# Attention output projection: the bias added by the tensor engine, and its result read straight from PSUM by the squaring and gating steps

A Trainium2 kernel in raw Bass, reviewed for correctness before it was run.

## The reference

~~~python
import numpy as np
import jax
import jax.numpy as jnp
def _softmax(x, axis=-1):
    return jax.nn.softmax(x, axis=axis)
def _gelu(x):
    return jax.nn.gelu(x, approximate=True)
def _silu(x):
    return jax.nn.silu(x)
def _sigmoid(x):
    return jax.nn.sigmoid(x)
def _layernorm(x, axis=-1, eps=1e-05):
    m = jnp.mean(x, axis=axis, keepdims=True)
    v = jnp.var(x, axis=axis, keepdims=True)
    return (x - m) / jnp.sqrt(v + eps)
def _scatter_add(tgt, idx, src, axis=0):
    return tgt.at[idx].add(src)
def _segment_sum(src, seg, n):
    return jax.ops.segment_sum(src, seg, n)
kernel_name = 'mk_cond_resid_d1_seqx_r4_1c5ae6'
def setup_inputs(seed: int=0):
    np.random.seed(seed)
    _w = jnp.asarray
    def _rec_inputs():
        import jax
        import jax.numpy as jnp
        _rk = jax.random.key(seed)
        x = -5.13e-06 + 0.01765 * jax.random.normal(jax.random.fold_in(_rk, 1), (128, 64, 256), jnp.float32)
        _lenS = 64 - jax.random.randint(jax.random.fold_in(_rk, 7), (128,), 0, max(1, 64 // 4) + 1, jnp.int32)
        _lenS2 = 64 - jax.random.randint(jax.random.fold_in(_rk, 8), (128,), 0, max(1, 64 // 4) + 1, jnp.int32)
        cond_1024 = 0.0061147 + 1.02565 * jax.random.normal(jax.random.fold_in(_rk, 11), (128, 256), jnp.float32)
        return (x, cond_1024)
    x, cond_1024 = _rec_inputs()
    def _L0_cond_setup():
        import math
        import jax, jax.numpy as jnp
        import numpy as np
        EPS = 1e-07
        MAX_TANH_ARG = 1.0 - 1e-05
        def _norm(x):
            return jnp.sqrt(jnp.sum(x * x, axis=-1, keepdims=True)).clip(EPS)
        def logmap0(x):
            n = _norm(x)
            return jnp.arctanh(jnp.clip(n, EPS, MAX_TANH_ARG)) * x / n
        def expmap0(v):
            n = _norm(v)
            return jnp.tanh(n) * v / n
        def mobius_add(x, y):
            x2 = jnp.sum(x * x, -1, keepdims=True)
            y2 = jnp.sum(y * y, -1, keepdims=True)
            xy = jnp.sum(x * y, -1, keepdims=True)
            num = (1 + 2 * xy + y2) * x + (1 - x2) * y
            den = (1 + 2 * xy + x2 * y2).clip(EPS)
            return num / den
        def plin(x, w, b):
            return expmap0(logmap0(x) @ w + b)
        def layer_norm(x, eps=1e-06):
            m = x.mean(-1, keepdims=True)
            v = ((x - m) ** 2).mean(-1, keepdims=True)
            return (x - m) / jnp.sqrt(v + eps)
        def _beta(a, b):
            return math.exp(math.lgamma(a) + math.lgamma(b) - math.lgamma(a + b))
        D, H, FF = (256, 16, 1024)
        HD = D // H
        BETA_N = _beta(D / 2, 0.5)
        BETA_H = _beta(HD / 2, 0.5)
        def _to_heads(p):
            B, S, _ = p.shape
            t = logmap0(p).reshape(B, S, H, HD) * (BETA_H / BETA_N)
            return expmap0(jnp.transpose(t, (0, 2, 1, 3)))
        def _from_heads(ph):
            B, _, S, _ = ph.shape
            t = logmap0(ph) * (BETA_N / BETA_H)
            t = jnp.transpose(t, (0, 2, 1, 3)).reshape(B, S, D)
            return expmap0(t)
        key = jax.random.key(seed)
        ks = jax.random.split(key, 20)
        B, S = (4, 256)
        x = expmap0(0.02 * jax.random.normal(ks[0], (B, S, D), jnp.float32))
        t_emb = jax.random.normal(ks[1], (B, 1, D), jnp.float32)
        g = lambda k, sh: 0.02 * jax.random.normal(k, sh, jnp.float32)
        return {'x': x, 't_emb': t_emb, 'w_q': g(ks[2], (D, D)), 'b_q': jnp.zeros((D,), jnp.float32), 'w_k': g(ks[3], (D, D)), 'b_k': jnp.zeros((D,), jnp.float32), 'w_v': g(ks[4], (D, D)), 'b_v': jnp.zeros((D,), jnp.float32), 'w_o': g(ks[5], (D, D)), 'b_o': jnp.zeros((D,), jnp.float32), 'w_f1': g(ks[6], (D, FF)), 'b_f1': jnp.zeros((FF,), jnp.float32), 'w_f2': g(ks[7], (FF, D)), 'b_f2': jnp.zeros((D,), jnp.float32), 'w_ada': g(ks[8], (D, 6 * D)), 'b_ada': jnp.zeros((6 * D,), jnp.float32)}
    _L0_cond_all = _L0_cond_setup()
    _L0_cond_in = {k: v for k, v in _L0_cond_all.items() if k in ('w_q', 'b_q', 'w_k', 'b_k', 'w_v', 'b_v', 'w_o', 'b_o', 'w_f1', 'b_f1', 'w_f2', 'b_f2', 'w_ada', 'b_ada')}
    del _L0_cond_all
    return {'x': x, 'cond_1024': cond_1024, 'L0_cond_w_q': _L0_cond_in['w_q'], 'L0_cond_b_q': _L0_cond_in['b_q'], 'L0_cond_w_k': _L0_cond_in['w_k'], 'L0_cond_b_k': _L0_cond_in['b_k'], 'L0_cond_w_v': _L0_cond_in['w_v'], 'L0_cond_b_v': _L0_cond_in['b_v'], 'L0_cond_w_o': _L0_cond_in['w_o'], 'L0_cond_b_o': _L0_cond_in['b_o'], 'L0_cond_w_f1': _L0_cond_in['w_f1'], 'L0_cond_b_f1': _L0_cond_in['b_f1'], 'L0_cond_w_f2': _L0_cond_in['w_f2'], 'L0_cond_b_f2': _L0_cond_in['b_f2'], 'L0_cond_w_ada': _L0_cond_in['w_ada'], 'L0_cond_b_ada': _L0_cond_in['b_ada']}
def reference(x, cond_1024, L0_cond_w_q, L0_cond_b_q, L0_cond_w_k, L0_cond_b_k, L0_cond_w_v, L0_cond_b_v, L0_cond_w_o, L0_cond_b_o, L0_cond_w_f1, L0_cond_b_f1, L0_cond_w_f2, L0_cond_b_f2, L0_cond_w_ada, L0_cond_b_ada):
    import jax
    import jax.numpy as jnp
    def _L0_cond_ref(x, t_emb, w_q, b_q, w_k, b_k, w_v, b_v, w_o, b_o, w_f1, b_f1, w_f2, b_f2, w_ada, b_ada):
        import math
        import jax, jax.numpy as jnp
        import numpy as np
        EPS = 1e-07
        MAX_TANH_ARG = 1.0 - 1e-05
        def _norm(x):
            return jnp.sqrt(jnp.sum(x * x, axis=-1, keepdims=True)).clip(EPS)
        def logmap0(x):
            n = _norm(x)
            return jnp.arctanh(jnp.clip(n, EPS, MAX_TANH_ARG)) * x / n
        def expmap0(v):
            n = _norm(v)
            return jnp.tanh(n) * v / n
        def mobius_add(x, y):
            x2 = jnp.sum(x * x, -1, keepdims=True)
            y2 = jnp.sum(y * y, -1, keepdims=True)
            xy = jnp.sum(x * y, -1, keepdims=True)
            num = (1 + 2 * xy + y2) * x + (1 - x2) * y
            den = (1 + 2 * xy + x2 * y2).clip(EPS)
            return num / den
        def plin(x, w, b):
            return expmap0(logmap0(x) @ w + b)
        def layer_norm(x, eps=1e-06):
            m = x.mean(-1, keepdims=True)
            v = ((x - m) ** 2).mean(-1, keepdims=True)
            return (x - m) / jnp.sqrt(v + eps)
        def _beta(a, b):
            return math.exp(math.lgamma(a) + math.lgamma(b) - math.lgamma(a + b))
        D, H, FF = (256, 16, 1024)
        HD = D // H
        BETA_N = _beta(D / 2, 0.5)
        BETA_H = _beta(HD / 2, 0.5)
        def _to_heads(p):
            B, S, _ = p.shape
            t = logmap0(p).reshape(B, S, H, HD) * (BETA_H / BETA_N)
            return expmap0(jnp.transpose(t, (0, 2, 1, 3)))
        def _from_heads(ph):
            B, _, S, _ = ph.shape
            t = logmap0(ph) * (BETA_N / BETA_H)
            t = jnp.transpose(t, (0, 2, 1, 3)).reshape(B, S, D)
            return expmap0(t)
        ada = t_emb @ w_ada + b_ada
        sh_msa, sc_msa, g_msa, sh_mlp, sc_mlp, g_mlp = jnp.split(ada, 6, axis=-1)
        residual = x
        xn = layer_norm(logmap0(x))
        xm = expmap0(xn * (1 + sc_msa) + sh_msa)
        q = _to_heads(plin(xm, w_q, b_q))
        k = _to_heads(plin(xm, w_k, b_k))
        v = _to_heads(plin(xm, w_v, b_v))
        qt, kt, vt = (logmap0(q), logmap0(k), logmap0(v))
        scores = jnp.einsum('bhqd,bhkd->bhqk', qt, kt) / math.sqrt(HD)
        attn = jax.nn.softmax(scores, axis=-1)
        out_h = expmap0(jnp.einsum('bhqk,bhkd->bhqd', attn, vt))
        attn_out = plin(_from_heads(out_h), w_o, b_o)
        attn_t = g_msa * logmap0(attn_out)
        x = mobius_add(residual, expmap0(attn_t))
        residual = x
        xn = layer_norm(logmap0(x))
        xm = expmap0(xn * (1 + sc_mlp) + sh_mlp)
        ff = plin(plin(xm, w_f1, b_f1), w_f2, b_f2)
        ff_t = g_mlp * logmap0(ff)
        return mobius_add(residual, expmap0(ff_t))
    x = x + _L0_cond_ref(x, cond_1024[:, None, :], L0_cond_w_q, L0_cond_b_q, L0_cond_w_k, L0_cond_b_k, L0_cond_w_v, L0_cond_b_v, L0_cond_w_o, L0_cond_b_o, L0_cond_w_f1, L0_cond_b_f1, L0_cond_w_f2, L0_cond_b_f2, L0_cond_w_ada, L0_cond_b_ada)
    return x
_drawn_inputs = setup_inputs
def setup_inputs(seed=0):
    import zlib
    import numpy as np
    out = dict(_drawn_inputs(seed))
    spreads = {'L0_cond_b_q': (0.0, 0.8),
     'L0_cond_b_k': (0.0, 0.8),
     'L0_cond_b_v': (0.0, 0.1),
     'L0_cond_b_o': (0.0, 0.1),
     'L0_cond_b_f1': (0.0, 0.1),
     'L0_cond_b_f2': (0.0, 0.1),
     'L0_cond_b_ada': (0.0, 0.1)}
    factors = {'L0_cond_w_q': 7.81, 'L0_cond_w_k': 6.267}
    for name, (base, spread) in spreads.items():
        noise = np.random.default_rng([zlib.crc32(name.encode()), seed]).standard_normal(out[name].shape)
        drawn = base * np.exp(spread * noise) if base else spread * noise
        out[name] = jnp.asarray(drawn.astype(out[name].dtype))
    for name, factor in factors.items():
        out[name] = (out[name] * factor).astype(out[name].dtype)
    return out
~~~

## The kernel before

This version passed the check below.

Parts that the change does not touch are left out, as marked.

~~~python
import math
from contextlib import ExitStack
import numpy as np
import concourse.bass as bass
from concourse import mybir
F32 = mybir.dt.float32
BF16 = mybir.dt.bfloat16
F16 = mybir.dt.float16
ALU = mybir.AluOpType
ACT = mybir.ActivationFunctionType
AX = mybir.AxisListType
P = 128
EPS = 1e-7
EPS2 = 1e-14
LN_TINY = 1e-18
LN_EPS = 1e-6
MAX_ARG = float(np.float32(1.0 - 1e-5))
AM = 0.5 * math.log((1 + MAX_ARG) / (1 - MAX_ARG))
QK_UP = 64.0
SERIES_BELOW = 0.25
def _beta(a, b):
    return math.exp(math.lgamma(a) + math.lgamma(b) - math.lgamma(a + b))
# ... lines 23 to 26 left out
def build(nc, x, cond, w_q, b_q, w_k, b_k, w_v, b_v, w_o, b_o, w_f1, b_f1, w_f2, b_f2, w_ada, b_ada, out):
    B, S, D = x.shape
    FF = w_f1.shape[1]
    H = 16
    HD = D // H
    C = D // P
    FC = FF // P
    TB = P // S
    T = B // TB
    HALF = T // 2
    RATIO = _beta(HD / 2, 0.5) / _beta(D / 2, 0.5)
    G = H // 2
    VW = HD + 1
    NF = 3 * H + 3
    SCALE = 1.0 / math.sqrt(HD)
    assert TB == 2 and C == 2 and H == 16 and HD == 16
    with ExitStack() as ctx:
        def sb(name, shape, dt=F32):
            return ctx.enter_context(nc.sbuf_tensor(name, shape, dt))
        def ps(name, shape):
            return ctx.enter_context(nc.psum_tensor(name, shape, F32))
        def sem(name):
            return ctx.enter_context(nc.semaphore(name))
        mod_dram = nc.dram_tensor("mod_rows", (B, 3 * D), F32).ap()
        mod2_dram = nc.dram_tensor("mod2_rows", (T // 2, TB, 2, 2 * D), F32).ap()
        gate2_dram = nc.dram_tensor("gate2_rows", (T // 2, TB, 2, D), F32).ap()
# ... lines 53 to 64 left out
        bada = scratch(6 * D)[0:1, :]
        ada = scratch(6 * D)
        condr = scratch(D)
        condT = scratch(D).rearrange("p (c n) -> p c n", c=C)
        b1col = scratch(FC)
        b1row = scratch(P)[0:FC, :]
        wqkv = sb("wqkv", [P, C, 3 * D])
        wo = sb("wo", [P, C, D])
        wff = sb("wff", [P, C, 2 * D])
        OUT_COLS = slice(P, P + D)
        NORM_COLS = slice(0, 4, 3)
        bqkv = sb("bqkv", [P, 3 * D])
        bo = sb("bo", [P, D])
        b2 = sb("b2", [P, D])
        ff_bias = sb("ff_bias", [P, 2 * D], BF16)
        ones16 = sb("ones16", [P, P], BF16)
        not_first = sb("not_first", [P, 2])
        bb = sb("bb", [P, 1])
        ident = sb("ident", [P, P])
        bn = sb("bn", [P, T, 6])
        arrays = sb("arrays", [P, 26, T])
        stats = sb("stats", [P, T, 4])
        mod = sb("mod", [P, 2, 2 * D])
        gate = sb("gate", [P, 2, D])
        lnx = sb("lnx", [P, D])
# ... lines 90 to 178 left out
        gate_in = [sem(f"gate_in{k}") for k in range(2)]
        ln_half = sem("ln_half"); t_ready = sem("t_ready"); t_squared = sem("t_squared")
        rt_ready = sem("rt_ready"); ln_rows = sem("ln_rows"); ct_ready = sem("ct_ready")
        tT_psum = sem("tT_psum"); tT_ready = sem("tT_ready")
        qkv_psum = sem("qkv_psum"); u_ready = sem("u_ready"); u_squared = sem("u_squared")
        heads_summed = sem("heads_summed"); rows_summed = sem("rows_summed"); roots_ready = sem("roots_ready"); rlim_ready = sem("rlim_ready")
        ln_taken = sem("ln_taken"); y0_ready = sem("y0_ready"); newton = sem("newton"); fac_ready = sem("fac_ready");
        qk_ready = sem("qk_ready"); high_ready = sem("high_ready"); low_ready = sem("low_ready"); again_ready = sem("again_ready"); v_ready = sem("v_ready")
        rows_begun = sem("rows_begun"); qkT_in = sem("qkT_in")
        s_psum = sem("s_psum"); p_ready = sem("p_ready")
        attend_begun = sem("attend_begun"); o_psum = sem("o_psum"); rden_ready = sem("rden_ready"); o_ready = sem("o_ready")
        oT_psum = sem("oT_psum"); oT_ready = sem("oT_ready")
        z_psum = sem("z_psum"); z_ready = sem("z_ready"); zg_ready = sem("zg_ready")
        xg_summed = sem("xg_summed"); z_squared = sem("z_squared"); zg_squared = sem("zg_squared")
        stats_kept = sem("stats_kept")
        factors_made = sem("factors_made"); alpha_made = sem("alpha_made"); sums_made = sem("sums_made")
        moment_step = sem("moment_step")
        mod2_in = [sem(f"mod2_in{k}") for k in range(2)]
        gate2_in = [sem(f"gate2_in{k}") for k in range(2)]
        bias_cleared = sem("bias_cleared"); bias_part = sem("bias_part")
        xa_ready = sem("xa_ready"); x1_ready = sem("x1_ready"); ln2_half = sem("ln2_half")
        t2_ready = sem("t2_ready"); t2_squared = sem("t2_squared"); rt2_ready = sem("rt2_ready"); ct2_ready = sem("ct2_ready")
        t2s_ready = sem("t2s_ready"); t2T_psum = sem("t2T_psum"); t2T_ready = sem("t2T_ready")
        ff_psum = sem("ff_psum"); qf_ready = sem("qf_ready"); hh_ready = sem("hh_ready"); rh_ready = sem("rh_ready"); ch_ready = sem("ch_ready")
        ff_ready = sem("ff_ready"); fg_ready = sem("fg_ready")
        ff_squared = sem("ff_squared"); fg_squared = sem("fg_squared"); xf_summed = sem("xf_summed")
        rf_ready = sem("rf_ready"); fin_step = sem("fin_step"); th_ready = sem("th_ready")
        ina_ready = sem("ina_ready"); al2_ready = sem("al2_ready"); be2_ready = sem("be2_ready"); diag_ready = sem("diag_ready")
        be2_half = sem("be2_half"); out_psum = sem("out_psum"); out_ready = sem("out_ready"); out_stored = sem("out_stored"); tail_half = sem("tail_half"); tail_ready = sem("tail_ready")
        (MEAN, VAR, XX, R1, OMX, ALPHA, BETA, MEAN1, R2, XX1, OMX1, W0, W1_, W2_, W3, W4, W5, W6, W7, W8,
         W9, W10, W11, W12, W13, Y1, ZMEAN, ZVAR, COV, AA, AB2, BB) = range(32)
        VAR1 = Y0 = R1
# ... lines 211 to 215 left out
        out_t = out.rearrange("(t b) s d -> (b s) t d", b=TB)
        def bcast(vec, n):
            return vec.rearrange("(a n) -> a n", a=1).broadcast_to([P, n])
        def mod_row(i, b, lo, hi):
# ... lines 220 to 223 left out
        L_A, L_B, L_C, L_D, L_E, L_H, L_L, L_G = 0, 1, 2, 3, 4, 5, 6, 7
        FIRST = 8
        M_A, M_Q, M_B, M_N, M_P, M_D, M_O = 0, 1, 2, 6, 7, 8, 9
        TURN = 8
        GROUP = 4
        TAIL = 3
        FIN_STEPS = 15
# ... lines 231 to 261 left out
        def _(sp):
            sp.dma_start(condr, cond[:, :]).then_inc(cond_in, 16)
            sp.dma_start(wada, w_ada.rearrange("(c p) n -> p c n", p=P)).then_inc(wada_in, 16)
            sp.dma_start(bada, b_ada.rearrange("(a n) -> a n", a=1)).then_inc(bada_in, 16)
            for k in range(8):
                n = T // 8
                sp.dma_start(x_all[:, n * k:n * k + n, :], x_t[:, n * k:n * k + n, :]).then_inc(x_in[k], 16)
            for k, (w, b) in enumerate(((w_q, b_q), (w_k, b_k), (w_v, b_v))):
                sp.dma_start(wqkv[:, :, k * D:k * D + D], w.rearrange("(c p) n -> p c n", p=P)).then_inc(wqkv_in, 16)
                sp.dma_start(bqkv[:, k * D:k * D + D], bcast(b, D)).then_inc(wqkv_in, 16)
            for e in range(2):
                sp.dma_start(wo[:, e, :], w_o.rearrange("(g e d) n -> e g d n", e=2, d=HD)[e]).then_inc(rows_in, 16)
            sp.dma_start(bo[:, :], bcast(b_o, D)).then_inc(rows_in, 16)
            sp.dma_start(b2[:, :], bcast(b_f2, D)).then_inc(rows_in, 16)
            sp.wait_ge(mod_stored, 16)
            def slot(h, off):
                if on(h, off, L_A):
                    i, k = 2 * h + off, off % 2
                    after(sp, t_ready, i - 1)
                    for b in range(TB):
                        sp.dma_start(mod[S * b:S * b + S, k, :], mod_row(i, b, 0, 2 * D)).then_inc(mod_in[k], 16)
                if on(h, off, L_H):
                    i, k = 2 * h + off - L_H, (off - L_H) % 2
                    sp.wait_ge(again_ready, 2 * i + 2)
                    after(sp, s_psum, i)
                    sp.sem_inc(rows_begun, 1)
                    sp.dma_start(qkT[:, :, :, :].rearrange("p a g n -> p (a g) n"),
                                 qk4s[k].rearrange("p a h r d -> p (a h r d)"), transpose=True).then_inc(qkT_in, 16)
                if on(h, off, L_L):
                    i, k = 2 * h + off - L_L, (off - L_L) % 2
                    after(sp, zg_ready, i - 1)
                    for b in range(TB):
                        sp.dma_start(gate[S * b:S * b + S, k, :], mod_row(i, b, 2 * D, 3 * D)).then_inc(gate_in[k], 16)
            run_tiles(sp, slot)
            def slot2(h, off):
                if on2(h, off, M_A):
                    i, k = TURN * h + off - M_A, (off - M_A) % 2
                    after(sp, t2_ready, 2 * (i - 1))
                    for b in range(TB):
                        sp.dma_start(mods2[k][S * b:S * b + S, :, :].rearrange("p j n -> p (j n)"),
                                     pair_row(mod2_dram, i, b)).then_inc(mod2_in[k], 16)
                if on2(h, off, M_Q):
# ... lines 304 to 316 left out
            sp.wait_ge(t_ready, T)
            sp.wait_ge(zg_ready, T)
            sp.wait_ge(u_ready, T)
            sp.wait_ge(o_psum, T)
# ... lines 321 to 323 left out
        def _(pool):
            pool.memset(ident[:, :], 0.0).then_inc(ident_made, 1)
            pool.wait_ge(ident_made, 1)
            pool.affine_select(out=ident[:, :], in_=ident[:, :], compare_op=ALU.not_equal, fill=1.0,
                               base=0, pattern=[[-1, P]], channel_multiplier=1).then_inc(ident_made, 1)
            pool.memset(c_fac[:, 0:2 * H], -0.5 * AM * QK_UP)
            pool.memset(c_fac[:, 2 * H:3 * H], -0.5 * AM / RATIO)
            pool.memset(c_fac[:, 3 * H:3 * H + 2], -0.5 * AM * RATIO * QK_UP)
            pool.memset(c_fac[:, 3 * H + 2:NF], -0.5 * AM)
            pool.memset(c_lim[:, 0:2], RATIO * QK_UP)
            pool.memset(c_lim[:, 2:3], 1.0)
            pool.memset(c_three[:, :], 3.0)
            pool.memset(c_mhalf[:, :], -0.5)
            pool.memset(c_tiny[:, :], LN_TINY).then_inc(consts_made, 1)
            pool.memset(ff_bias[:, :], 0.0).then_inc(bias_cleared, 1)
            pool.memset(ones16[:, :], 1.0).then_inc(bias_cleared, 1)
            pool.wait_ge(consts_made, 1)
            pool.memset(v[:, :, :, :], 1.0).then_inc(ones_set, 1)
            def token_root(i, k):
                pool.wait_ge(t_squared, i + 1)
                after(pool, ct_ready, i - 1)
                pool.tensor_tensor(rt[:, k:k + 1], ss_t[:, k:k + 1], c_mhalf[:, 0:1], ALU.pow).then_inc(rt_ready, 1)
            def head_roots(i):
                pool.wait_ge(y0_ready, i + 1)
                pool.wait_ge(rows_summed, i + 1)
                after(pool, roots_ready, i)
                pool.tensor_tensor(nw[:, 0, :], y0[:, :], y0[:, :], ALU.mult).then_inc(newton, 1)
                pool.wait_ge(newton, 4 * i + 1)
                pool.tensor_tensor(nw[:, 1, :], nw[:, 0, :], hs[:, :], ALU.mult).then_inc(newton, 1)
                pool.wait_ge(newton, 4 * i + 2)
                pool.tensor_tensor(nw[:, 2, :], nw[:, 1, :], c_three[:, :], ALU.subtract).then_inc(newton, 1)
                pool.wait_ge(newton, 4 * i + 3)
                pool.tensor_tensor(nw[:, 3, :], nw[:, 2, :], y0[:, :], ALU.mult).then_inc(newton, 1)
# ... lines 357 to 359 left out
            def scale_v(i, k):
# ... lines 361 to 363 left out
                pool.tensor_tensor(v[:, k, :, 0:HD], u[:, k, 2 * D:3 * D].rearrange("p (h d) -> p h d", d=HD),
                                   fac[:, 2 * H:3 * H].unsqueeze(2).broadcast_to([P, H, HD]), ALU.mult).then_inc(v_ready, 1)
            def low_parts(i, k):
                pool.wait_ge(high_ready, i + 1)
# ... lines 368 to 371 left out
                pool.tensor_tensor(low, qk[:, :].rearrange("p (a h d) -> p a h d", a=2, d=HD), big[:, :, :, 0, :],
                                   ALU.subtract).then_inc(low_ready, 1)
            def keep_stats(i, k):
                pool.wait_ge(z_squared, i + 1)
                pool.wait_ge(zg_squared, i + 1)
                pool.wait_ge(xg_summed, i + 1)
                pool.tensor_copy(stats[:, bass.ds(i, 1), :].rearrange("p a n -> p (a n)"), st[:, k, :]).then_inc(stats_kept, 1)
            def slot(h, off):
                if on(h, off, L_C):
# ... lines 381 to 433 left out
        def _(act):
# ... lines 435 to 442 left out
            act.activation(ada[:, 0:4 * D], p_qkv[:, :], ACT.Copy).then_inc(ada_made, 1)
            act.activation(ada[:, 4 * D:6 * D], p_oz[:, :], ACT.Copy).then_inc(ada_made, 1)
            act.wait_ge(ada_made, 2)
            act.dma_start(mod_dram[:, :], ada[:, 0:3 * D]).then_inc(mod_stored, 16)
# ... lines 447 to 472 left out
            act.activation(wff[:, 0, 3 * P:4 * P], s_bank[2][:, P:2 * P], ACT.Copy, scale=2.0).then_inc(ffw_made, 1)
            act.activation(bias_left[0:3, OUT_COLS], p_oz[0:3, 0:D], ACT.Copy).then_inc(ffw_made, 1)
            act.activation(bias_left[0:3, :].rearrange("p (b n) -> p b n", n=P)[:, NORM_COLS, :],
                           p_oz[0:3, D:2 * D].rearrange("p (b n) -> p b n", n=P), ACT.Copy, scale=2.0).then_inc(ffw_made, 1)
            def high_parts(i, k):
                act.wait_ge(qk_ready, 2 * i + 2)
# ... lines 479 to 489 left out
            def square_u(i, k):
                act.wait_ge(u_ready, i + 1)
                after(act, heads_summed, i)
                act.activation(usq[:, :], u[:, k, :], ACT.Square).then_inc(u_squared, 1)
            def square_t(i, k):
                act.wait_ge(t_ready, i + 1)
                after(act, rt_ready, i - 1)
                after(act, t_squared, i)
                act.activation(junk[:, 0, :], t[:, :], ACT.Square, accum_out=ss_t[:, k:k + 1]).then_inc(t_squared, 1)
            def inverse_norms(i):
                act.wait_ge(rows_summed, i + 1)
                after(act, y0_ready, i)
                act.activation(lnh[:, :], hs[:, :], ACT.Ln, bias=c_tiny[:, 0:1]).then_inc(ln_taken, 1)
                act.wait_ge(ln_taken, i + 1)
                after(act, roots_ready, i)
                act.activation(y0[:, :], lnh[:, :], ACT.Exp, scale=-0.5).then_inc(y0_ready, 1)
            def square_z(i, k):
                act.wait_ge(z_ready, i + 1)
                after(act, stats_kept, i - 1)
                after(act, z_squared, i)
                act.activation(junk[:, 1, :], z[:, :], ACT.Square, accum_out=st[:, k, 0:1]).then_inc(z_squared, 1)
            def square_zg(i, k):
                act.wait_ge(zg_ready, i + 1)
                after(act, zg_squared, i)
                act.activation(junk[:, 2, :], g_all[:, bass.ds(i, 1), :].rearrange("p a d -> p (a d)"),
                               ACT.Square, accum_out=st[:, k, 3:4]).then_inc(zg_squared, 1)
            def exp_scores(i):
                act.wait_ge(s_psum, i + 1)
                after(act, o_psum, i)
                act.activation(pT[:, :, :, :].rearrange("p e g n -> p (e g n)"), p_s[:, :],
                               ACT.Exp, scale=SCALE / (QK_UP * QK_UP)).then_inc(p_ready, 1)
            def slot(h, off):
                if on(h, off, L_D):
# ... lines 523 to 555 left out
            def square_t2(i, j, k):
# ... lines 557 to 559 left out
                after(act, t2_squared, n - 1)
                act.activation(junk2[:, 0, j, :], t2[:, k, j, :], ACT.Square, accum_out=ss2[:, j:j + 1]).then_inc(t2_squared, 1)
            def clip_rows(i, j, k):
                act.wait_ge(ct2_ready, i + 1)
# ... lines 564 to 570 left out
            def square_ff(i, j, q, col):
                n = 2 * i + j
                act.wait_ge(ff_ready, n + 1)
                after(act, ff_squared, n - 1)
                act.activation(junk2[:, 1, j, :], ff[:, j, :], ACT.Square, accum_out=fst[:, q, 0, col + j:col + j + 1]).then_inc(ff_squared, 1)
            def square_fg(i, j, r, q, col):
                n = 2 * i + j
                act.wait_ge(fg_ready, n + 1)
                after(act, fg_squared, n - 1)
                act.activation(junk2[:, 2, j, :], fgs[r][:, j, :], ACT.Square, accum_out=fst[:, q, 1, col + j:col + j + 1]).then_inc(fg_squared, 1)
            def tanh_norm(g):
                act.wait_ge(fin_step, FIN_STEPS * g + 5)
                act.activation(th[:, :], fin[:, 4, :], ACT.Tanh).then_inc(th_ready, 1)
            def diagonals(i, k, q, col, g):
# ... lines 585 to 587 left out
                for j in range(2):
                    for n, fac2 in enumerate((al2, be2)):
                        act.activation(diags[k][j][n], ident[:, :], ACT.Copy, scale=fac2[:, q, col + j:col + j + 1]).then_inc(diag_ready, 1)
            def evac_out(i, k):
                act.wait_ge(out_psum, i + 1)
# ... lines 593 to 623 left out
        def _(pe):
# ... lines 625 to 628 left out
            pe.wait_ge(b1_in, 16)
            pe.transpose(p_t[:, D:D + FC], b1row, ident[0:FC, 0:FC]).then_inc(condT_psum, 1)
            pe.wait_ge(w1_in, 16)
            for k in range(FC // 2):
                after(pe, w1T_made, k - 1)
                for m in range(4):
                    fc, c = 2 * k + m // 2, m % 2
                    mm = pe.transpose(s_bank[2 + k % 2][:, m * P:m * P + P], w1[:, c, fc * P:fc * P + P], ident[:, :])
                mm.then_inc(w1T_psum, 1)
            pe.wait_ge(wada_in, 16)
            pe.wait_ge(scale_plus, 2)
# ... lines 640 to 642 left out
            for n, bank in enumerate((p_qkv[:, 0:512], p_qkv[:, 512:1024], p_oz[:, :])):
                for c in range(C):
                    pe.matmul(bank, condT[:, c, :], wada[:, c, n * 512:n * 512 + 512], start=c == 0, stop=False)
                mm = pe.matmul(bank, one_row, bada[:, n * 512:n * 512 + 512], start=False, stop=True)
            mm.then_inc(ada_psum, 1)
            pe.wait_ge(w1T_made, FC // 2)
            pe.wait_ge(w2_in, 16)
# ... lines 650 to 661 left out
            inner_sum(p_t[:, 2:3], lambda fc: b1rep[:, fc, :], lambda fc: b1col[:, fc:fc + 1]).then_inc(ffw_psum, 1)
            pe.wait_ge(ffw_made, 1)
            pe.wait_ge(wqkv_in, 96)
            pe.wait_ge(rows_in, 64)
            def transpose_t(i):
                pe.wait_ge(t_ready, i + 1)
                after(pe, tT_ready, i)
                for c in range(C):
                    mm = pe.transpose(p_t[:, c * P:c * P + P], t[:, c * P:c * P + P], ident[:, :])
                mm.then_inc(tT_psum, 1)
            def output_waits(i):
                pe.wait_ge(o_ready, i + 1)
                after(pe, z_ready, i)
            def transpose_o(i):
                for b in range(TB):
                    mm = pe.transpose(p_oz[:, b * P:b * P + P], o[:, b, :, :].rearrange("p g d -> p (g d)"), ident[:, :])
                mm.then_inc(oT_psum, 1)
            def project_o(i):
                pe.wait_ge(oT_ready, i + 1)
                for c in range(C):
                    mm = pe.matmul(p_oz[:, 0:D], oT[:, c, :, :].rearrange("p b s -> p (b s)"), wo[:, c, :], start=c == 0, stop=c == C - 1)
                mm.then_inc(z_psum, 1)
            def scores_wait(i):
                pe.wait_ge(qkT_in, 16 * i + 16)
                after(pe, p_ready, i)
            def scores(i):
                for g in range(G):
                    for e in range(2):
                        rows = slice(64 * e, 64 * e + 64)
                        for b in range(TB):
                            tok = slice(S * b, S * b + S)
                            col = 512 * e + S * g
                            mm = pe.matmul(p_s[tok, col:col + S], qkT[rows, 1, g, tok], qkT[rows, 0, g, tok], start=True, stop=True,
                                           skip_group_check=True)
                mm.then_inc(s_psum, 1)
            def qkv(i, k, a):
                if a == 0:
# ... lines 699 to 703 left out
            def attend(i, k):
# ... lines 705 to 708 left out
                for g in range(G):
                    for b in range(TB):
                        keys = slice(S * b, S * b + S)
                        for e in range(2):
                            col = 512 * b + g * VW
                            mm = pe.matmul(p_o[S * e:S * e + S, col:col + VW], pT[keys, e, g, :], v[keys, k, 2 * g + e, :],
                                           start=True, stop=True, skip_group_check=True)
                mm.then_inc(o_psum, 1)
            def slot(h, off):
                if isinstance(h, int) and 2 * h + off == 2:
# ... lines 719 to 729 left out
                if on(h, off, L_L):
                    output_waits(2 * h + off - L_L)
                if on(h, off, L_H):
                    scores_wait(2 * h + off - L_H)
                if on(h, off, L_L):
                    transpose_o(2 * h + off - L_L)
# ... lines 736 to 740 left out
            def transpose_t2(i, k):
                pe.wait_ge(t2s_ready, 2 * i + 2)
                after(pe, t2T_ready, i)
                for m in range(4):
                    mm = pe.transpose(p_t[:, m * P:m * P + P], t2s[:, k, m // 2, (m % 2) * P:(m % 2) * P + P], ident[:, :])
                mm.then_inc(t2T_psum, 1)
            def inner_start(i, k):
                after(pe, qf_ready, 2 * (i - 1))
# ... lines 749 to 751 left out
            def inner(i, j, k):
                pe.wait_ge(t2T_ready, i + 1)
                for c in range(C):
                    mm = pe.matmul((p_qkv, p_s)[k][:, 512 * j + c * P:512 * j + 512], t2T[:, k, j, c, :], wff[:, c, c * P:2 * D],
                                   start=False, stop=c == C - 1)
                mm.then_inc(ff_psum, 1)
            def add_up(i, k, r):
                pe.wait_ge(diag_ready, 4 * i + 4)
                pe.wait_ge(fg_ready, 2 * i + 2)
                after(pe, out_ready, i - 1)
                for j in range(2):
# ... lines 763 to 766 left out
                    mm = pe.matmul(acc, diags[k][j][1], fgs[r][:, j, :], start=False, stop=True)
                mm.then_inc(out_psum, 1)
            def slot2(h, off):
                slots = TURN * h + off
# ... lines 771 to 782 left out
        def _(dve):
# ... lines 784 to 787 left out
            dve.wait_ge(b1rep_made, 1)
            dve.tensor_copy(b1rep, b1col.unsqueeze(2).broadcast_to([P, FC, P])).then_inc(b1rep_made, 1)
            dve.wait_ge(bada_in, 16)
            for n in (1, 4):
                dve.tensor_scalar(bada[:, n * D:n * D + D], bada[:, n * D:n * D + D], 1.0, None, ALU.add).then_inc(scale_plus, 1)
            n = T // 8
            for k in range(8):
# ... lines 795 to 804 left out
            def tt(dst, a, b, f):
                step(dve.tensor_tensor(row(dst), row(a), row(b), f))
            def ts(dst, a, s1, f1_, s2=None, f2_=None):
                if f2_ is None:
                    step(dve.tensor_scalar(row(dst), row(a), s1, None, f1_))
# ... lines 810 to 848 left out
            def scale_of_norm(dst):
                take_rsq(W4)
                tt(dst, W12, W4, ALU.mult)
            def tile_of(big, i):
                return big[:, bass.ds(i, 1), :].rearrange("p a d -> p (a d)")
            def modulate(i, k, half):
                dve.wait_ge(mod_in[k], 32 * half + 32)
                after(dve, t_ready, i)
                dve.scalar_tensor_tensor(out=lnx[:, :], in0=tile_of(x_all, i), scalar=arrays[:, MEAN, bass.ds(i, 1)],
                                         in1=mod[:, k, D:2 * D], op0=ALU.subtract, op1=ALU.mult).then_inc(ln_half, 1)
            dve.wait_ge(bn_done, T)
            part = lambda k: bn[:, :, k]
# ... lines 861 to 874 left out
            log_map_series()
            log_map_norm(VAR)
            modulate(0, 0, 0)
            scale_of_norm(R1)
            dve.wait_ge(wqkv_in, 96)
            dve.wait_ge(rows_in, 64)
            dve.wait_ge(ones_set, 1)
            dve.wait_ge(mod_stored, 16)
            dve.wait_ge(ada_stored, 64)
            def split_ff_bias():
                bias, left = ff_bias[0:3, :], bias_left[0:3, :]
                dve.wait_ge(ffw_made, 8)
                dve.tensor_scalar(not_first[:, 0:1], ident[:, 0:1], 1.0, None, ALU.subtract).then_inc(bias_part, 1)
                dve.wait_ge(bias_part, 1)
                dve.tensor_tensor(not_first[:, 1:2], not_first[:, 0:1], ident[:, 1:2], ALU.add).then_inc(bias_part, 1)
                dve.wait_ge(bias_cleared, 2)
                dve.wait_ge(bias_part, 2)
                for n in range(2):
                    dve.tensor_copy(bias, left).then_inc(bias_part, 1)
                    dve.wait_ge(bias_part, 2 * n + 3)
                    dve.scalar_tensor_tensor(out=left, in0=bias, scalar=not_first[0:3, n:n + 1], in1=left,
                                             op0=ALU.mult, op1=ALU.add).then_inc(bias_part, 1)
                    dve.wait_ge(bias_part, 2 * n + 4)
                dve.tensor_copy(bias, left).then_inc(ff_bias_made, 1)
            def shift_t(i, k):
                dve.wait_ge(ln_half, i + 1)
                after(dve, tT_psum, i)
                after(dve, t_squared, i)
                dve.scalar_tensor_tensor(out=t[:, :], in0=lnx[:, :], scalar=arrays[:, R1, bass.ds(i, 1)],
                                         in1=mod[:, k, 0:D], op0=ALU.mult, op1=ALU.add).then_inc(t_ready, 1)
            def clip_t(i, k):
                dve.wait_ge(rt_ready, i + 1)
                after(dve, u_ready, i - 1)
                dve.tensor_scalar(ct[:, k:k + 1], rt[:, k:k + 1], AM, 1.0, ALU.mult, ALU.min).then_inc(ct_ready, 1)
            def project(i, k):
# ... lines 910 to 920 left out
            def sum_rows(i):
                dve.wait_ge(heads_summed, i + 1)
                dve.tensor_reduce(hs[:, 3 * H:NF], hs[:, 0:3 * H].rearrange("p (a h) -> p a h", h=H), AX.X, ALU.add).then_inc(rows_summed, 1)
            def softmax_sums(i):
                dve.wait_ge(o_psum, i + 1)
                after(dve, o_ready, i)
                dve.reciprocal(rden[:, :, :], p_oh[:, :, :, HD]).then_inc(rden_ready, 1)
            def normalise(i):
                dve.wait_ge(rden_ready, i + 1)
                after(dve, oT_psum, i)
                dve.tensor_tensor(o[:, :, :, :], p_oh[:, :, :, 0:HD],
                                  rden[:, :, :].unsqueeze(3).broadcast_to([P, TB, G, HD]), ALU.mult).then_inc(o_ready, 1)
            def add_bo(i):
                dve.wait_ge(z_psum, i + 1)
                after(dve, z_squared, i)
                after(dve, zg_ready, i)
                dve.tensor_tensor(z[:, :], p_oz[:, 0:D], bo[:, :], ALU.add).then_inc(z_ready, 1)
            def gate_z(i, k, half):
                dve.wait_ge(z_ready, i + 1)
                dve.wait_ge(gate_in[k], 32 * half + 32)
                after(dve, stats_kept, i - 1)
                dve.scalar_tensor_tensor(out=tile_of(g_all, i), in0=z[:, :], scalar=1.0, in1=gate[:, k, :],
                                         op0=ALU.mult, op1=ALU.mult, accum_out=st[:, k, 1:2]).then_inc(zg_ready, 1)
            def dot_x(i, k):
                dve.wait_ge(zg_ready, i + 1)
                after(dve, xg_summed, i)
                dve.scalar_tensor_tensor(out=junk[:, 3, :], in0=tile_of(x_all, i), scalar=1.0, in1=tile_of(g_all, i),
                                         op0=ALU.mult, op1=ALU.mult, accum_out=st[:, k, 2:3]).then_inc(xg_summed, 1)
            def limit(i):
                dve.wait_ge(roots_ready, i + 1)
                after(dve, fac_ready, i)
                dve.tensor_tensor(rlim[:, :], roots[:, 3 * H:NF], c_lim[:, :], ALU.min).then_inc(rlim_ready, 1)
            def factors(i):
                dve.wait_ge(rlim_ready, i + 1)
                after(dve, qk_ready, 2 * i)
                after(dve, v_ready, i)
                dve.tensor_tensor(fac[:, :].rearrange("p (a h) -> p a h", a=3),
                                  roots[:, 0:3 * H].rearrange("p (a h) -> p a h", a=3),
                                  rlim[:, :].unsqueeze(2).broadcast_to([P, 3, H]), ALU.min).then_inc(fac_ready, 1)
            def scale_qk(i, k):
                dve.wait_ge(fac_ready, i + 1)
                after(dve, low_ready, i)
                for a in range(2):
                    part = slice(a * D, a * D + D)
                    dve.tensor_tensor(qk[:, part].rearrange("p (h d) -> p h d", d=HD), u[:, k, part].rearrange("p (h d) -> p h d", d=HD),
                                      fac[:, a * H:a * H + H].unsqueeze(2).broadcast_to([P, H, HD]), ALU.mult).then_inc(qk_ready, 1)
            def repeat_parts(i, k):
                dve.wait_ge(high_ready, i + 1)
# ... lines 969 to 973 left out
            def slot(h, off):
# ... lines 975 to 985 left out
                    sum_rows(2 * h + off - L_D)
                if on(h, off, L_L):
                    softmax_sums(2 * h + off - L_L)
                if on(h, off, L_C):
                    clip_t(2 * h + off - L_C, (off - L_C) % 2)
                if on(h, off, L_L):
                    normalise(2 * h + off - L_L)
                if on(h, off, L_E):
                    repeat_parts(2 * h + off - L_E, (off - L_E) % 2)
                if on(h, off, L_C):
                    project(2 * h + off - L_C, (off - L_C) % 2)
                if on(h, off, L_G):
                    gate_z(2 * h + off - L_G, (off - L_G) % 2, h + (off - L_G) // 2)
                    dot_x(2 * h + off - L_G, (off - L_G) % 2)
                if isinstance(h, int) and 2 * h + off == T + L_L - 1:
                    split_ff_bias()
                if on(h, off, L_L):
                    add_bo(2 * h + off - L_L)
            for s in range(T + L_G):
                slot(s // 2, s % 2)
            def first_sum(i, j):
                n = 2 * i + j
                dve.wait_ge(xa_ready, n + 1)
                g = tile_of(g_all, n)
                dve.scalar_tensor_tensor(out=g, in0=g, scalar=arrays[:, BETA, bass.ds(n, 1)], in1=xa[:, j, :],
                                         op0=ALU.mult, op1=ALU.add).then_inc(x1_ready, 1)
            def scale_t2(i, j, k, half):
                n = 2 * i + j
                dve.wait_ge(mod2_in[k], 32 * half + 32)
                dve.wait_ge(x1_ready, n + 1)
                after(dve, t2_ready, n - 1)
                dve.scalar_tensor_tensor(out=lnx2[j][:, :], in0=tile_of(g_all, n), scalar=arrays[:, MEAN1, bass.ds(n, 1)],
                                         in1=mods2[k][:, j, D:2 * D], op0=ALU.subtract, op1=ALU.mult).then_inc(ln2_half, 1)
            dve.wait_ge(stats_kept, T)
            sm = lambda k: stats[:, :, k]
# ... lines 1021 to 1085 left out
            def inner_square(i, j, k):
# ... lines 1087 to 1090 left out
                dve.scalar_tensor_tensor(out=junk2[:, 3, j, :].rearrange("p (b n) -> p b n", n=P), in0=(p_qkv, p_s)[k][:, 512 * j:512 * j + 512].rearrange("p (b n) -> p b n", n=P)[:, NORM_COLS, :],
                                         scalar=1.0, in1=t2s[:, k, j, :].rearrange("p (b n) -> p b n", n=P), op0=ALU.mult, op1=ALU.mult,
                                         accum_out=qf[:, j:j + 1]).then_inc(qf_ready, 1)
            def inner_norm(i):
                dve.wait_ge(qf_ready, 2 * i + 2)
# ... lines 1096 to 1101 left out
            def mlp_output(i, j, k):
# ... lines 1103 to 1106 left out
                dve.scalar_tensor_tensor(out=ff[:, j, :], in0=(p_qkv, p_s)[k][:, 512 * j + P:512 * j + P + D], scalar=ch[:, j:j + 1],
                                         in1=b2[:, :], op0=ALU.mult, op1=ALU.add).then_inc(ff_ready, 1)
            def gate_mlp(i, j, k, r, half):
                n = 2 * i + j
                dve.wait_ge(ff_ready, n + 1)
                dve.wait_ge(gate2_in[k], 32 * half + 32)
                after(dve, out_psum, i - (TURN - 1))
                dve.tensor_tensor(fgs[r][:, j, :], ff[:, j, :], gates2[k][:, j, :], ALU.mult).then_inc(fg_ready, 1)
# ... lines 1115 to 1208 left out
_WEIGHTS = ["w_q", "b_q", "w_k", "b_k", "w_v", "b_v", "w_o", "b_o", "w_f1", "b_f1", "w_f2", "b_f2", "w_ada", "b_ada"]
_INS = ["x", "cond_1024"] + ["L0_cond_" + n for n in _WEIGHTS]
def kernel(**inputs):
# ... lines 1212 to 1215 left out
    for name in _INS:
        a = np.ascontiguousarray(inputs[name])
        arrays[f"in_{name}"] = a
        args.append(nc.dram_tensor(f"in_{name}", a.shape, mybir.dt.from_np(a.dtype), kind="ExternalInput").ap())
    out = nc.dram_tensor("out", inputs["x"].shape, F32, kind="ExternalOutput").ap()
# ... lines 1221 to 1224 left out
~~~

## The change

The change removes the VectorE pass that copied the output projection from PSUM to SBUF while adding `b_o`. The bias is split once into three bf16 rows in `bo3`, and a ones matmul opens each accumulation group in `p_oz[:, D:2 * D]` with it. ScalarE's `square_z` and VectorE's `gate_z` then read the finished sum directly from PSUM. Gating moves one slot earlier, and its gate rows are loaded one slot earlier to match.

~~~diff
--- before.py
+++ after.py
@@ -73,9 +73,10 @@
         wff = sb("wff", [P, C, 2 * D])
         OUT_COLS = slice(P, P + D)
         NORM_COLS = slice(0, 4, 3)
         bqkv = sb("bqkv", [P, 3 * D])
-        bo = sb("bo", [P, D])
+        bo3 = sb("bo3", [P, D], BF16)
+        bo_left = g_all[0:3, T - 5, :]
         b2 = sb("b2", [P, D])
         ff_bias = sb("ff_bias", [P, 2 * D], BF16)
         ones16 = sb("ones16", [P, P], BF16)
         not_first = sb("not_first", [P, 2])
@@ -187,16 +188,16 @@
         rows_begun = sem("rows_begun"); qkT_in = sem("qkT_in")
         s_psum = sem("s_psum"); p_ready = sem("p_ready")
         attend_begun = sem("attend_begun"); o_psum = sem("o_psum"); rden_ready = sem("rden_ready"); o_ready = sem("o_ready")
         oT_psum = sem("oT_psum"); oT_ready = sem("oT_ready")
-        z_psum = sem("z_psum"); z_ready = sem("z_ready"); zg_ready = sem("zg_ready")
+        z_psum = sem("z_psum"); zg_ready = sem("zg_ready")
         xg_summed = sem("xg_summed"); z_squared = sem("z_squared"); zg_squared = sem("zg_squared")
         stats_kept = sem("stats_kept")
         factors_made = sem("factors_made"); alpha_made = sem("alpha_made"); sums_made = sem("sums_made")
         moment_step = sem("moment_step")
         mod2_in = [sem(f"mod2_in{k}") for k in range(2)]
         gate2_in = [sem(f"gate2_in{k}") for k in range(2)]
-        bias_cleared = sem("bias_cleared"); bias_part = sem("bias_part")
+        bias_cleared = sem("bias_cleared"); bo_part = sem("bo_part"); bo3_ready = sem("bo3_ready"); bias_part = sem("bias_part")
         xa_ready = sem("xa_ready"); x1_ready = sem("x1_ready"); ln2_half = sem("ln2_half")
         t2_ready = sem("t2_ready"); t2_squared = sem("t2_squared"); rt2_ready = sem("rt2_ready"); ct2_ready = sem("ct2_ready")
         t2s_ready = sem("t2s_ready"); t2T_psum = sem("t2T_psum"); t2T_ready = sem("t2T_ready")
         ff_psum = sem("ff_psum"); qf_ready = sem("qf_ready"); hh_ready = sem("hh_ready"); rh_ready = sem("rh_ready"); ch_ready = sem("ch_ready")
@@ -270,9 +271,9 @@
                 sp.dma_start(wqkv[:, :, k * D:k * D + D], w.rearrange("(c p) n -> p c n", p=P)).then_inc(wqkv_in, 16)
                 sp.dma_start(bqkv[:, k * D:k * D + D], bcast(b, D)).then_inc(wqkv_in, 16)
             for e in range(2):
                 sp.dma_start(wo[:, e, :], w_o.rearrange("(g e d) n -> e g d n", e=2, d=HD)[e]).then_inc(rows_in, 16)
-            sp.dma_start(bo[:, :], bcast(b_o, D)).then_inc(rows_in, 16)
+            sp.dma_start(bo_left, b_o.rearrange("(a n) -> a n", a=1).broadcast_to([3, D])).then_inc(rows_in, 16)
             sp.dma_start(b2[:, :], bcast(b_f2, D)).then_inc(rows_in, 16)
             sp.wait_ge(mod_stored, 16)
             def slot(h, off):
                 if on(h, off, L_A):
@@ -286,10 +287,10 @@
                     after(sp, s_psum, i)
                     sp.sem_inc(rows_begun, 1)
                     sp.dma_start(qkT[:, :, :, :].rearrange("p a g n -> p (a g) n"),
                                  qk4s[k].rearrange("p a h r d -> p (a h r d)"), transpose=True).then_inc(qkT_in, 16)
-                if on(h, off, L_L):
-                    i, k = 2 * h + off - L_L, (off - L_L) % 2
+                if on(h, off, L_H):
+                    i, k = 2 * h + off - L_H, (off - L_H) % 2
                     after(sp, zg_ready, i - 1)
                     for b in range(TB):
                         sp.dma_start(gate[S * b:S * b + S, k, :], mod_row(i, b, 2 * D, 3 * D)).then_inc(gate_in[k], 16)
             run_tiles(sp, slot)
@@ -336,8 +337,9 @@
             pool.memset(c_mhalf[:, :], -0.5)
             pool.memset(c_tiny[:, :], LN_TINY).then_inc(consts_made, 1)
             pool.memset(ff_bias[:, :], 0.0).then_inc(bias_cleared, 1)
             pool.memset(ones16[:, :], 1.0).then_inc(bias_cleared, 1)
+            pool.memset(bo3[:, :], 0.0).then_inc(bias_cleared, 1)
             pool.wait_ge(consts_made, 1)
             pool.memset(v[:, :, :, :], 1.0).then_inc(ones_set, 1)
             def token_root(i, k):
                 pool.wait_ge(t_squared, i + 1)
@@ -503,12 +505,12 @@
                 act.wait_ge(ln_taken, i + 1)
                 after(act, roots_ready, i)
                 act.activation(y0[:, :], lnh[:, :], ACT.Exp, scale=-0.5).then_inc(y0_ready, 1)
             def square_z(i, k):
-                act.wait_ge(z_ready, i + 1)
+                act.wait_ge(z_psum, i + 1)
                 after(act, stats_kept, i - 1)
                 after(act, z_squared, i)
-                act.activation(junk[:, 1, :], z[:, :], ACT.Square, accum_out=st[:, k, 0:1]).then_inc(z_squared, 1)
+                act.activation(junk[:, 1, :], p_oz[:, D:2 * D], ACT.Square, accum_out=st[:, k, 0:1]).then_inc(z_squared, 1)
             def square_zg(i, k):
                 act.wait_ge(zg_ready, i + 1)
                 after(act, zg_squared, i)
                 act.activation(junk[:, 2, :], g_all[:, bass.ds(i, 1), :].rearrange("p a d -> p (a d)"),
@@ -670,17 +672,20 @@
                     mm = pe.transpose(p_t[:, c * P:c * P + P], t[:, c * P:c * P + P], ident[:, :])
                 mm.then_inc(tT_psum, 1)
             def output_waits(i):
                 pe.wait_ge(o_ready, i + 1)
-                after(pe, z_ready, i)
+                after(pe, z_squared, i)
+                after(pe, zg_ready, i)
             def transpose_o(i):
                 for b in range(TB):
                     mm = pe.transpose(p_oz[:, b * P:b * P + P], o[:, b, :, :].rearrange("p g d -> p (g d)"), ident[:, :])
                 mm.then_inc(oT_psum, 1)
             def project_o(i):
                 pe.wait_ge(oT_ready, i + 1)
+                pe.wait_ge(bo3_ready, 1)
+                pe.matmul(p_oz[:, D:2 * D], ones16[:, :], bo3[:, :], start=True, stop=False)
                 for c in range(C):
-                    mm = pe.matmul(p_oz[:, 0:D], oT[:, c, :, :].rearrange("p b s -> p (b s)"), wo[:, c, :], start=c == 0, stop=c == C - 1)
+                    mm = pe.matmul(p_oz[:, D:2 * D], oT[:, c, :, :].rearrange("p b s -> p (b s)"), wo[:, c, :], start=False, stop=c == C - 1)
                 mm.then_inc(z_psum, 1)
             def scores_wait(i):
                 pe.wait_ge(qkT_in, 16 * i + 16)
                 after(pe, p_ready, i)
@@ -883,19 +888,14 @@
             dve.wait_ge(ada_stored, 64)
             def split_ff_bias():
                 bias, left = ff_bias[0:3, :], bias_left[0:3, :]
                 dve.wait_ge(ffw_made, 8)
-                dve.tensor_scalar(not_first[:, 0:1], ident[:, 0:1], 1.0, None, ALU.subtract).then_inc(bias_part, 1)
-                dve.wait_ge(bias_part, 1)
-                dve.tensor_tensor(not_first[:, 1:2], not_first[:, 0:1], ident[:, 1:2], ALU.add).then_inc(bias_part, 1)
-                dve.wait_ge(bias_cleared, 2)
-                dve.wait_ge(bias_part, 2)
                 for n in range(2):
                     dve.tensor_copy(bias, left).then_inc(bias_part, 1)
-                    dve.wait_ge(bias_part, 2 * n + 3)
+                    dve.wait_ge(bias_part, 2 * n + 1)
                     dve.scalar_tensor_tensor(out=left, in0=bias, scalar=not_first[0:3, n:n + 1], in1=left,
                                              op0=ALU.mult, op1=ALU.add).then_inc(bias_part, 1)
-                    dve.wait_ge(bias_part, 2 * n + 4)
+                    dve.wait_ge(bias_part, 2 * n + 2)
                 dve.tensor_copy(bias, left).then_inc(ff_bias_made, 1)
             def shift_t(i, k):
                 dve.wait_ge(ln_half, i + 1)
                 after(dve, tT_psum, i)
@@ -929,18 +929,26 @@
                 dve.wait_ge(rden_ready, i + 1)
                 after(dve, oT_psum, i)
                 dve.tensor_tensor(o[:, :, :, :], p_oh[:, :, :, 0:HD],
                                   rden[:, :, :].unsqueeze(3).broadcast_to([P, TB, G, HD]), ALU.mult).then_inc(o_ready, 1)
-            def add_bo(i):
+            def split_bo():
+                dve.wait_ge(bias_cleared, 3)
+                dve.tensor_scalar(not_first[:, 0:1], ident[:, 0:1], 1.0, None, ALU.subtract).then_inc(bo_part, 1)
+                dve.wait_ge(bo_part, 1)
+                dve.tensor_tensor(not_first[:, 1:2], not_first[:, 0:1], ident[:, 1:2], ALU.add).then_inc(bo_part, 1)
+                dve.wait_ge(bo_part, 2)
+                for n in range(2):
+                    dve.tensor_copy(bo3[0:3, :], bo_left).then_inc(bo_part, 1)
+                    dve.wait_ge(bo_part, 2 * n + 3)
+                    dve.scalar_tensor_tensor(out=bo_left, in0=bo3[0:3, :], scalar=not_first[0:3, n:n + 1], in1=bo_left,
+                                             op0=ALU.mult, op1=ALU.add).then_inc(bo_part, 1)
+                    dve.wait_ge(bo_part, 2 * n + 4)
+                dve.tensor_copy(bo3[0:3, :], bo_left).then_inc(bo3_ready, 1)
+            def gate_z(i, k, half):
                 dve.wait_ge(z_psum, i + 1)
-                after(dve, z_squared, i)
-                after(dve, zg_ready, i)
-                dve.tensor_tensor(z[:, :], p_oz[:, 0:D], bo[:, :], ALU.add).then_inc(z_ready, 1)
-            def gate_z(i, k, half):
-                dve.wait_ge(z_ready, i + 1)
                 dve.wait_ge(gate_in[k], 32 * half + 32)
                 after(dve, stats_kept, i - 1)
-                dve.scalar_tensor_tensor(out=tile_of(g_all, i), in0=z[:, :], scalar=1.0, in1=gate[:, k, :],
+                dve.scalar_tensor_tensor(out=tile_of(g_all, i), in0=p_oz[:, D:2 * D], scalar=1.0, in1=gate[:, k, :],
                                          op0=ALU.mult, op1=ALU.mult, accum_out=st[:, k, 1:2]).then_inc(zg_ready, 1)
             def dot_x(i, k):
                 dve.wait_ge(zg_ready, i + 1)
                 after(dve, xg_summed, i)
@@ -994,14 +1002,15 @@
                     repeat_parts(2 * h + off - L_E, (off - L_E) % 2)
                 if on(h, off, L_C):
                     project(2 * h + off - L_C, (off - L_C) % 2)
                 if on(h, off, L_G):
-                    gate_z(2 * h + off - L_G, (off - L_G) % 2, h + (off - L_G) // 2)
                     dot_x(2 * h + off - L_G, (off - L_G) % 2)
+                if s == 3:
+                    split_bo()
                 if isinstance(h, int) and 2 * h + off == T + L_L - 1:
                     split_ff_bias()
                 if on(h, off, L_L):
-                    add_bo(2 * h + off - L_L)
+                    gate_z(2 * h + off - L_L, (off - L_L) % 2, h + (off - L_L) // 2)
             for s in range(T + L_G):
                 slot(s // 2, s % 2)
             def first_sum(i, j):
                 n = 2 * i + j
~~~

## The check

The check is the build for the chip, then a run in the instruction-level simulator with its race detector on. The run must end, and the outputs must be finite and agree with the reference within bounds. The ways it can end:

A. it passes
B. a data race: two accesses to the same memory (SBUF, PSUM or DRAM) that nothing orders, a PSUM bank conflict among them
C. a semaphore race: a wait that different increments can meet, or an increment or clear that is not ordered with a wait and can change what the wait sees
D. deadlock or hang: instructions wait on each other for ever, whether the build finds the cycle, the simulator stops, or the run times out
E. NaN or inf turns up in an output or on the way
F. wrong values: finite, but they differ from the reference by more than the check allows
G. a read of memory that was never written or still holds another tile's data, or an access out of bounds
H. the build refuses the kernel: no space, an operand or instruction that the hardware rules do not allow, or a check of the builder such as low-precision accumulation
I. the chip stops the program with an error

## The review, before the run

**Least trusted: two readers of `p_oz`.**
- `p_oz` is 512 fp32 columns, which is one 2 KiB bank.
- Previously only VectorE's `add_bo` read the projection from PSUM, and ScalarE squared the SBUF copy `z` after `z_ready`.
- Now ScalarE runs `act.wait_ge(z_psum, i + 1)` and reads `p_oz[:, D:2 * D]`. VectorE runs `dve.wait_ge(z_psum, i + 1)` and reads the same columns on all 128 partitions.
- Both are released by the same increment. `square_z` otherwise waits on `stats_kept` and its own `z_squared`. `gate_z` otherwise waits on `gate_in` and `stats_kept`. Neither waits for the other's work on tile i, so the two reads are unordered for every tile.
- The Trainium skill's PSUM page says that two engines on one bank and quadrant collide even when both only read, and that colliding readers mostly get wrong data. No line closes this. The open question is whether the detector counts a read against a read.

**PE writes against those reads.** `output_waits(i)` waits for `z_squared` and `zg_ready` to reach i before the next transposes enter the bank. The bias matmul follows `oT_ready`. This is safe.

**Deadlock.**
- PE now needs `square_z(i-1)` before it transposes tile i. ScalarE's slot order is not shown. If `square_z(s-7)` came after an evacuation of tile s-6's transposes in the same slot, PE and ScalarE would wait on each other. The old `z_ready` wait did not have this hazard.
- `gate_z(i)` needs `stats_kept` ≥ i-1, so tile i-2 must be kept. Its `dot_x` is in VectorE slot i+5, before `gate_z(i)` at the end of slot i+6. This is fine.
- SP loads gate i in slot i+5 after `zg_ready` ≥ i-1. `gate_z(i-2)` ends slot i+4, so this is fine.

**Gate counts.** Two DMAs give 32 per tile. With L_L = 6, `h + (off - L_L) // 2` equals h-3, which is i//2, and k equals off. The waits match. Buffer k is reloaded only after tile i-2's gating.

**Bias split.**
- `bo_part` reaches 1 and 2 for `not_first`, then 3, 4, 5, 6 in the loop. The waits are 1, 2, 3, 4, 5, 6.
- `bias_part` now counts 1 to 4 against waits 1 to 4.
- `bias_cleared` gets three Pool memsets, and `split_bo` waits for 3 before slot 3's writes. PE sees `ones16` and `bo3` through `bo3_ready`.
- `not_first` leaves rows holding high, middle and low parts, so their sum restores `b_o` closely. Rows 3 to 127 are zero.

**Storage.** `bo_left` lies in `g_all` tile T-5 = 59. `rows_in` still totals 64, and VectorE waits for it. `gate_z(59)` overwrites the tile much later, behind its wait on `z_psum`, which PE raises only after waiting for `bo3_ready`. The scratch carve-up is not shown; the visible sizes suggest it ends below tile 59.

**Accumulation.** The bf16 matmul has `start=True`, and both fp32 matmuls have `start=False`. The transposes in columns 0 to 255 are already evacuated when the bank's written bits are cleared. Shapes are [128,128] by [128,256], within one bank.

**Operands.** `gate_z` has one PSUM input, and ScalarE may read PSUM. `s` in `slot` is the enclosing loop variable, so `s == 3` works.

**Statistics.** `gate_z` and `square_z` wait for `stats_kept` ≥ i-1 before reusing `st[:, k]`. `dot_x` and `square_zg` follow through `zg_ready`.

Chances: A 0.40, B 0.44, C 0.01, D 0.08, E 0.01, F 0.02, G 0.01, H 0.02, I 0.01.

Forecast: B

## The result

The version failed with a data race.

~~~text
PsumBankConflict: PSUM bank conflict (core 0): Activation READ(p_oz) and the earlier DVE READ(p_oz) both use PSUM bank 3, partitions 0-31, and nothing orders them: the earlier instruction is DVE instruction #169 and engine Activation is only synchronized with DVE instructions through #168. Two engines may not access one 2048-byte PSUM bank within the same 32-partition quadrant at the same time, reads included and whether or not their bytes overlap (here partitions 0-127 on DVE and 0-127 on Activation): the bank is one single-ported RAM per partition and the hardware does not arbitrate. On trn2 the NEFF runs to completion and NRT reports TRAINIUM_NC_ERROR_TYPE_PSUM_COLLISION (NRT_EXEC_COMPLETED_WITH_ERR, code 1004), a colliding read can return corrupted data and a colliding Activation or DVE write is mostly dropped; measured for every pairing of a PE write, an Activation read or write and a DVE read or write in one block, clean across quadrants and across banks. Order the two with a semaphore wait, or put them on different banks. (neuron-cc's scheduler fences such pairs, in a pass concourse does not run; Tile serializes the accesses to each PSUM bank.)
Prior Instruction I-5536 : DVE TensorScalarPtr wait:S[gate_in0]>=32 out=[dt.float32@g_all_set:[[16384, 128], [1, 256]], dt.float32@st_set+1:[[8, 128], [1, 1]]] in=[dt.float32@p_oz_set+256:[[512, 128], [1, 256]], 1, dt.float32@gate_set:[[512, 128], [1, 256]]] op0=AluOpType.mult reverse0=False op1=AluOpType.mult reverse1=False apply_transpose=False is_tensor_scalar_addr=False is_scalar_tensor_tensor=True is_tensor_tensor_scan=False negate_second_output=False  update:S[zg_ready]++1
Current Instruction I-1248 : ACT Activation wait:S[z_psum]>=1 out=[dt.bfloat16@junk_set+256:[[1024, 128], [1, 256]], dt.float32@st_set:[[8, 128], [1, 1]]] in=[dt.float32@p_oz_set+256:[[512, 128], [1, 256]], 0, 1, 0] func=ActivationFunctionType.Square  update:S[z_squared]++1
~~~

## The repair

A later version passed the same check. Against the failing version:

~~~diff
--- before.py
+++ after.py
@@ -500,19 +500,19 @@
                 act.activation(junk[:, 0, :], t[:, :], ACT.Square, accum_out=ss_t[:, k:k + 1]).then_inc(t_squared, 1)
             def inverse_norms(i):
                 act.wait_ge(rows_summed, i + 1)
                 after(act, y0_ready, i)
                 act.activation(lnh[:, :], hs[:, :], ACT.Ln, bias=c_tiny[:, 0:1]).then_inc(ln_taken, 1)
                 act.wait_ge(ln_taken, i + 1)
                 after(act, roots_ready, i)
                 act.activation(y0[:, :], lnh[:, :], ACT.Exp, scale=-0.5).then_inc(y0_ready, 1)
             def square_z(i, k):
-                act.wait_ge(z_psum, i + 1)
+                act.wait_ge(zg_ready, i + 1)
                 after(act, stats_kept, i - 1)
                 after(act, z_squared, i)
                 act.activation(junk[:, 1, :], p_oz[:, D:2 * D], ACT.Square, accum_out=st[:, k, 0:1]).then_inc(z_squared, 1)
             def square_zg(i, k):
                 act.wait_ge(zg_ready, i + 1)
                 after(act, zg_squared, i)
                 act.activation(junk[:, 2, :], g_all[:, bass.ds(i, 1), :].rearrange("p a d -> p (a d)"),
                                ACT.Square, accum_out=st[:, k, 3:4]).then_inc(zg_squared, 1)
             def exp_scores(i):
~~~

## Why

**What changed the bank's readers.** Before the change, `add_bo` on VectorE was the only reader of the projection among the lines shown. It wrote the SBUF tile `z`. ScalarE's `square_z` waited for `z_ready` and read `z`, so it did not touch PSUM. The change removes the copy into `z` and makes both consumers read the matmul result:

- `square_z` on ScalarE waits with `act.wait_ge(z_psum, i + 1)` and reads `p_oz[:, D:2 * D]`.
- `gate_z` on VectorE waits with `dve.wait_ge(z_psum, i + 1)` and has `in0=p_oz[:, D:2 * D]`.

Both cover all 128 partitions of one bank. The one increment at the end of `project_o` releases both. The other waits of each do not name the other's work on the same tile: `square_z` has `stats_kept` and its own `z_squared`, while `gate_z` has `gate_in[k]` and `stats_kept`.

**Which tile.** The ScalarE instruction in the message waits `S[z_psum]>=1`. Since the code waits for `i + 1`, this is tile 0. The VectorE instruction waits `S[gate_in0]>=32`. With `32 * half + 32` that means half 0 and buffer 0, and its output starts at the beginning of `g_all`. It is tile 0 as well. Both inputs are `p_oz_set+256`, which is column `D`.

**The tool's arithmetic.** `gate_z(0)` is "DVE instruction #169", and ScalarE is "only synchronized with DVE instructions through #168". ScalarE therefore had no edge covering this instruction, and `gate_z(0)` had none from `square_z(0)`. The two reads of bank 3 may overlap, which the tool reports as a PSUM bank conflict. No written byte is shared. The conflict lies in the bank's single port.

**The repair.** It changes one line: `square_z` now waits with `act.wait_ge(zg_ready, i + 1)`. `gate_z(i)` increments `zg_ready` on completion, so ScalarE's read of tile i starts after VectorE's read of tile i has ended. The earlier wait on `z_psum` is not lost. `gate_z(i)` itself waited for `z_psum` to reach `i + 1`, so `zg_ready` implies it.

The opposite pairing, `gate_z(i+1)` against `square_z(i)`, was already ordered. `gate_z(i+1)` needs `z_psum` from `project_o(i+1)`. That follows `output_waits(i+1)`, which runs `after(pe, z_squared, i + 1)`. The body of `after` is left out; read as a wait for the given count, it holds until `square_z(i)` is done.

The new wait adds no cycle visible in the printed lines, because `gate_z(i)` does not wait for `square_z(i)`. The later version passed. This is a cure: the pair of reads that the tool named now has a semaphore edge, and the check reported no other conflict. The price is that squaring can no longer overlap gating. No timing is shown.

**Lines with no part in it.** `split_bo`, the renumbered `bias_part`, the third `bias_cleared` increment, the ones matmul and the gate loads moved to `L_H` stay untouched in the repair.

**Not settled.** The output does not show which wait brought ScalarE up to #168. It also does not show how often the two reads would really overlap. Making `gate_z` wait for `z_squared` instead would order the pair in the other direction. That was not run.

## On a chip

It would do harm if the two reads overlap in time. The Trainium skill's PSUM page reports that a ScalarE read with a VectorE read on one bank and quadrant raised `PSUM_COLLISION` (status 1004) on every measured execute, with colliding readers mostly getting wrong data. This kernel was not run on a chip, so the overlap itself is not shown.

## The review in hindsight

The review was right. The step that decided it was listing the waits of both new readers and concluding "Neither waits for the other's work on tile i, so the two reads are unordered for every tile." The tool named that very pair, at tile 0.

One flaw is real. The review wrote "The open question is whether the detector counts a read against a read" and left 0.40 on a pass. The page it had just cited gives reads against reads as a collision, so a detector that models this rule should count them. With no ordering line found, the evidence supported a firmer forecast.

The deadlock suspicion about `after(pe, z_squared, i)` depended on ScalarE's slot order, which is left out. The later version keeps that wait and passes, so the suspicion did not come true there.

## What to carry to other kernels

When a change drops an SBUF copy and lets several engines read a matmul result straight from PSUM, list all readers of that bank and find, for each pair of reads on different engines, a semaphore edge that orders them. A shared wait on the producer orders each reader after the matmul but does not order the readers against each other. Two unordered reads of one bank and quadrant by different engines count as a conflict, so check that one reader waits for the other's completion, and that the next write to the bank waits for both readers.
